# A change to a kernel

A Trainium2 kernel in raw Bass. Each change is traced through the code before it is run; then its result is given, and at the end why.

## The kernel

This version passes the check below. Parts that the changes do not touch are left out, as marked.

~~~python
import concourse.bass as bass
from concourse import mybir
from contextlib import ExitStack
def gated_attention_moe(nc, x, xT, ctxT, wkT, bk, gamma, beta, g_att, g_ffn, rw, w1, w2, wg, wu, wd, out):
    f32 = mybir.dt.float32
    i32 = mybir.dt.int32
    u32 = mybir.dt.uint32
    f16 = mybir.dt.float16
    bf16 = mybir.dt.bfloat16
    ALU = mybir.AluOpType
    ACT = mybir.ActivationFunctionType
    AX = mybir.AxisListType
    P = 128
    T, D = x.shape
    NT = T // P
    HT = NT // 2
    KC = D // P
    C = ctxT.shape[0]
    NBATCH = 4
    TB = T // NBATCH
    E = rw.shape[1]
    TOPK = 2
    F2 = w1.shape[2]
    F = F2 // 2
    FC = F // P
# ... lines 26 to 28 left out
    SCALE = float(D) ** -0.5
    LN_EPS, SIM_EPS = 1e-5, 1e-6
    MAGIC = float(0x5F3759DF)
    H_SCALE = 2.0 ** 11
    LOW = 2.0 ** 11
    EXP = float(2 ** 23)
    x_t = x.rearrange("(t p) d -> p t d", p=P)
    out_t = out[0:T, :].rearrange("(t p) d -> p t d", p=P)
    h_dram = nc.dram_tensor("h_rows", (T + P, D), f32).ap()
    h_t = h_dram[0:T, :].rearrange("(t p) d -> p t d", p=P)
    ctx = ExitStack()
    with ctx:
        def sb(name, shape, dt=f32):
            return ctx.enter_context(nc.sbuf_tensor(name, shape, dt))
        def sem(name):
            return ctx.enter_context(nc.semaphore(name))
        bank = [ctx.enter_context(nc.psum_tensor(f"bank{i}", [P, 512], f32)) for i in range(8)]
        x_sb = sb("x_sb", [P, NT, D])
        xT_sb = sb("xT_sb", [P, KC, T])
        h_sb = xT_sb[:, :, :].rearrange("p k (a d) -> p (k a) d", d=D)
        early = sb("early", [P, 4, T])
# ... lines 50 to 57 stand in the diff
        wg_sb = sb("wg_sb", [P, KC, SI])
        wu_sb = sb("wu_sb", [P, KC, SI])
        wd_sb = sb("wd_sb", [P, SC, D])
        N1, N2 = KC * F2, FC * D
        stage = sb("stage", [P, 2, N1 + N2])
        w1h = sb("w1h", [P, E, KC, F2], f16)
        w1l = sb("w1l", [P, E, KC, F2], f16)
        w2h = sb("w2h", [P, E, FC, D], f16)
        w2l = sb("w2l", [P, E, FC, D], f16)
        warm = sb("warm", [P, 2 * D], bf16)
        zeros = warm[:, :].bitcast(f32)
        ident = sb("ident", [P, P])
        before = sb("before", [P, P], bf16)
        ones = sb("ones", [P, P])
# ... lines 72 to 79 left out
        cmean = sb("cmean", [C, NBATCH])
        kvc_sb = sb("kvc_sb", [P, NT, C])
        stats = sb("stats", [P, NT, 6])
        mvx = sb("mvx", [P, NT, 2])
        mvs = sb("mvs", [P, NT, 2])
        mvh = sb("mvh", [P, NT, 2])
        var = sb("var", [P, NT])
        r_y = sb("r_y", [P, NT])
        r_p = sb("r_p", [P, NT])
        r_q = sb("r_q", [P, NT])
# ... lines 90 to 96 stand in the diff
        einv = sb("einv", [P, NT])
        mid = sb("mid", [P, NT, D])
        z_sb = mid[:, :, :]
        hot_j = mid[:, :, :].rearrange("p t (a j) -> p (t a) j", j=P)
        hT_sb = sb("hT_sb", [P, KC, T])
        spare = xT_sb[:, :, :].rearrange("p k t -> p (k t)")
# ... lines 103 to 125 left out
        slotf = sb("slotf", [P, TOPK * NT])
        sloti = sb("sloti", [P, TOPK * NT], i32)
        posi = sb("posi", [P, 2, TOPK * NT], i32)
        posf = sb("posf", [P, 2, TOPK * NT])
        tab = sb("tab", [P, 2, NB])
        padrow = sb("padrow", [P, NB])
# ... lines 132 to 148 stand in the diff
        yhi = [flat[:, (6 + i) * D:(7 + i) * D] for i in range(3)]
        half = flat[:, 9 * D:14 * D].bitcast(f16)
        xTh = [half[:, (2 * i) * D:(2 * i + 1) * D] for i in range(3)]
        xTl = [half[:, (2 * i + 1) * D:(2 * i + 2) * D] for i in range(3)]
# ... lines 153 to 168 stand in the diff
        aT_done, ah_ready, al_ready, y_done, yhi_ready, y_ready, y_added = (
            sem(n) for n in ("aT_done", "ah_ready", "al_ready", "y_done", "yhi_ready", "y_ready", "y_added"))
        SIM_BANK = (5, 7, 0, 1)
        G_BANK, U_BANK, Y_BANK = (0, 1), (2, 7), (3, 4)
        YB_BANK = (3, 4, 7)
        def sim_of(t):
            return bank[SIM_BANK[t // 2]][:, (t % 2) * D:(t % 2 + 1) * D]
# ... lines 176 to 198 stand in the diff
            sp.dma_start(out[T:T + P, :], zeros).then_inc(sum_out, 16)
            for hf in range(2):
# ... lines 201 to 208 stand in the diff
            sp.wait_ge(h_out, 48)
            sp.wait_ge(sum_out, 48)
            sp.wait_ge(y_added, 16 * NB)
        @block.gpsimd
        def _(pool):
            pool.memset(ctx_sb[C:C + 1, :], 1.0).then_inc(ones_row, 1)
# ... lines 215 to 218 left out
            pool.memset(ones[:, :], 1.0)
# ... lines 220 to 225 left out
            pool.iota(steps[:, :, :], [[0, E], [P, NT]], base=0, channel_multiplier=0,
                      allow_small_or_imprecise_dtypes=True).then_inc(pool_step, 1)
            pool.wait_ge(pool_step, 1)
            pool.affine_select(out=ident[:, :], in_=ident[:, :], compare_op=ALU.not_equal, fill=1.0,
                               base=0, pattern=[[-1, P]], channel_multiplier=1)
            pool.affine_select(out=before[:, :], in_=before[:, :], compare_op=ALU.is_gt, fill=0.0,
# ... lines 232 to 248 stand in the diff
            for b in range(NB):
                if b + 3 < NB:
                    pool.wait_ge(xT_done, b + 1)
                    gather(b + 3)
                pool.wait_ge(y_ready, b + 1)
                if b:
                    pool.wait_ge(y_added, 16 * b)
                pool.indirect_dma_start(out=out, out_offset=bass.IndirectOffsetOnAxis(ap=rows[:, b:b + 1], axis=0),
                                        in_=ysb[b % 3], in_offset=None, compute_op=ALU.add).then_inc(y_added, 16)
# ... lines 258 to 275 stand in the diff
            link(dve.tensor_scalar(cmean[:, :], cmean[:, :], -1.0 / TB, None, ALU.mult))
            for b in range(NBATCH):
                last = dve.tensor_scalar(ctxc_sb[:, b * TB:(b + 1) * TB], ctx_sb[0:C, b * TB:(b + 1) * TB],
                                         cmean[:, b:b + 1], None, ALU.add)
            last.then_inc(ctxc_ready, 1)
            dve.wait_ge(x_in, 16)
            for t in range(NT):
                last = dve.bn_stats(stats[:, t, :], x_sb[:, t, :])
            link(last)
            for t in range(NT):
                last = dve.bn_aggr(mvx[:, t, :], stats[:, t, :])
            link(last)
            link(dve.tensor_scalar(var[:, :], mvx[:, :, 1], LN_EPS, None, ALU.add))
            rsqrt(rx[:, :], var[:, :], 0, NT)
            link(dve.tensor_scalar(rx[:, :], rx[:, :], SCALE, None, ALU.mult))
            for t in range(NT):
                if t % 2 == 0:
                    dve.wait_ge(sim_done, t // 2 + 1)
                last = dve.bn_stats(stats[:, t, :], sim_of(t))
# ... lines 295 to 332 stand in the diff
                for t in range(NT):
                    last = dve.max(top[:, t, :], logit[:, t, :])
                link(last)
                dve.tensor_tensor(dlt[:, :], top[:, :, 1], top[:, :, 0], ALU.subtract).then_inc(dlt_ready, 1)
            def pick():
                for t in range(NT):
# ... lines 339 to 346 left out
                dve.tensor_tensor(picks[:, 0:NT, :], hot_e[:, 0, :, :], hot_e[:, 1, :, :], ALU.add).then_inc(picks_ready, 1)
            def scores():
                dve.wait_ge(edlt_ready, 1)
                link(dve.tensor_scalar(score[:, 0, :], edlt[:, :], 1.0, None, ALU.add))
                link(dve.reciprocal(score[:, 0, :], score[:, 0, :]))
                link(dve.tensor_scalar(score[:, 0, :], score[:, 0, :], tanhs[:, 1:2], None, ALU.mult))
                link(dve.tensor_tensor(score[:, 1, :], score[:, 0, :], edlt[:, :], ALU.mult))
            def starts():
                dve.wait_ge(pre_done, 1)
                link(dve.tensor_copy(pre[:, :, :].rearrange("p t e -> p (t e)"), bank[5][:, 0:(NT + 1) * E]))
                link(dve.tensor_tensor(over[:, :, :], pre[:, NT, :].unsqueeze(2).to_broadcast([P, E, NT]), steps[:, :, :], ALU.is_gt))
                link(dve.tensor_reduce(nblk[:, :], over[:, :, :], AX.X, ALU.add))
                link(dve.tensor_tensor(cum[:, :, :], upto[:, :, :], nblk[:, :].unsqueeze(1).to_broadcast([P, E, E]), ALU.mult))
                link(dve.tensor_reduce(bend[:, :], cum[:, :, :], AX.X, ALU.add))
                link(dve.tensor_tensor(sstart[:, :], bend[:, :], nblk[:, :], ALU.subtract))
                link(dve.tensor_scalar(sstart[:, :], sstart[:, :], float(P), None, ALU.mult))
                link(dve.tensor_tensor(pre[:, 0:NT, :], pre[:, 0:NT, :], sstart[:, :].unsqueeze(1).to_broadcast([P, NT, E]), ALU.add))
            def slots():
# ... lines 365 to 367 left out
                link(dve.tensor_reduce(slotf[:, :], slotp[:, :, :, :].rearrange("p k t e -> p (k t) e"), AX.X, ALU.add))
                link(dve.tensor_copy(sloti[:, :], slotf[:, :]))
                dve.tensor_scalar(posi[:, 0, :], sloti[:, :], P.bit_length() - 1, None, ALU.logical_shift_right)
# ... lines 371 to 384 left out
            def block_experts():
                link(dve.tensor_tensor(bge[:, :, :], iota_b[:, :].unsqueeze(2).to_broadcast([P, NB, E]),
                                       bend[:, :].unsqueeze(1).to_broadcast([P, NB, E]), ALU.is_ge))
                link(dve.tensor_reduce(bexp[:, :], bge[:, :, :], AX.X, ALU.add))
# ... lines 389 to 392 left out
            def slot_rows():
                dve.wait_ge(tab_done, 1)
                link(dve.tensor_copy(tab[:, :, :].rearrange("p a b -> p (a b)"), bank[5][:, 0:2 * NB]))
                link(dve.tensor_scalar(padrow[:, :], tab[:, 0, :], 0.0, row_of[:, 0:1], ALU.is_equal, ALU.mult))
                link(dve.tensor_tensor(padrow[:, :], padrow[:, :], tab[:, 0, :], ALU.subtract))
                dve.tensor_scalar(rows[:, :], padrow[:, :], float(T), None, ALU.add).then_inc(rows_ready, 1)
            def factors():
                for m in range(2):
                    link(dve.tensor_tensor(bnm[:, :, :], bge[:, :, :], nexp[:, m, :].unsqueeze(1).to_broadcast([P, NB, E]), ALU.mult))
                    link(dve.tensor_reduce(bnx[:, m, :], bnm[:, :, :], AX.X, ALU.add))
                dve.tensor_scalar(silu_f[:, :].bitcast(i32), bnx[:, 0, :], 39.0, EXP, ALU.add, ALU.mult)
                dve.tensor_scalar(act_f[:, :].bitcast(i32), bnx[:, 0, :], -EXP, 181.0 * EXP, ALU.mult, ALU.add)
                link(dve.scalar_tensor_tensor(y_x[:, :], bnx[:, 0, :], 2.0, bnx[:, 1, :], ALU.mult, ALU.add))
                link(dve.tensor_scalar(y_x[:, :], y_x[:, :], -81.0, 0.0, ALU.add, ALU.max))
# ... lines 407 to 451 stand in the diff
            def a_low(i):
                dve.wait_ge(ah_ready, i + 1)
                dve.scalar_tensor_tensor(aTl, aTh, -LOW, bank[6][:, :], ALU.mult, ALU.add).then_inc(al_ready, 1)
            def y_sum(i, s, added):
                dve.wait_ge(yhi_ready, i + 1)
                if added is not None:
                    dve.wait_ge(y_added, added)
                dve.scalar_tensor_tensor(ysb[s], bank[YB_BANK[s]][:, D:2 * D], y_fl[:, bass.ds(i, 1)], yhi[s],
                                         ALU.mult, ALU.add).then_inc(y_ready, 1)
# ... lines 461 to 474 left out
                    y_sum(i - 1, u, (i - 3) * 16)
            i = NB - 1
            a_low(i - 1)
            mult(i)
            y_sum(i - 1, (i - 1) % 3, 16 * (i - 3))
            a_low(i)
# ... lines 481 to 495 stand in the diff
            se.wait_ge(kvc_done, 1)
            se.activation(kvc_sb[:, :, :].rearrange("p t c -> p (t c)"), bank[2][:, :], ACT.Copy).then_inc(kvc_ready, 1)
# ... lines 498 to 521 stand in the diff
                    se.activation(h_sb[:, t, :], x_sb[:, t, :], ACT.Identity, bias=offh[:, t:t + 1], scale=rh[:, t:t + 1]).then_inc(h_ready, 1)
            def hT_of(hf):
                for k in range(KC):
                    se.wait_ge(hT_done, hf * KC + k + 1)
                    se.activation(hT_sb[:, k, hf * 512:(hf + 1) * 512], bank[(5, 4)[k]][:, :], ACT.Copy).then_inc(hT_ready, 1)
            normed(0)
            hT_of(0)
            normed(1)
            n_up = 0
# ... lines 531 to 559 stand in the diff
            def y_high(i, s):
                se.wait_ge(y_done, i + 1)
                se.activation(yhi[s], bank[YB_BANK[s]][:, 0:D], ACT.Copy, scale=y_f[:, bass.ds(i, 1)]).then_inc(yhi_ready, 1)
            x_high(0, 0)
            x_high(1, 1)
            se.wait_ge(factors_ready, 1)
# ... lines 566 to 579 left out
        def _(pe):
            pe.wait_ge(warm_ready, 1)
            for n in range(8):
                pe.matmul(bank[7][:, :], warm[:, 0:P], warm[:, :], start=True, stop=True)
            pe.wait_ge(ctx_in, 16)
            pe.wait_ge(wk_in, 32)
            pe.wait_ge(ones_row, 1)
            for n in range(2):
                pe.matmul(bank[n][0:C, :], wk_sb[:, :], ctx_sb[:, n * 512:(n + 1) * 512], start=True, stop=True).then_inc(kvT_done, 1)
            pe.wait_ge(ctxc_ready, 1)
            for t in range(NT):
                last = pe.matmul(bank[2][:, t * C:(t + 1) * C], ctxc_sb[:, t * P:(t + 1) * P], wk_sb[0:C, :], start=True, stop=True)
# ... lines 592 to 594 left out
            for b in range(NBATCH):
                o = bank[3 + b // 2][0:C, (b % 2) * TB:(b % 2 + 1) * TB]
                for k in range(KC):
                    last = pe.matmul(o, kvc_sb[:, b * KC + k, :], xT_sb[:, k, b * TB:(b + 1) * TB], start=(k == 0), stop=(k == KC - 1))
                if b % 2:
                    last.then_inc(oT_done, 1)
            pe.wait_ge(kvT_ready, 2)
            for t in range(NT):
                if t % HT == 0:
                    pe.wait_ge(oT_ready, t // HT + 1)
                b = t * P // TB
# ... lines 606 to 614 stand in the diff
                    tt = hf * HT + t
                    for k in range(KC):
                        last = pe.matmul(bank[3][:, tt * E:(tt + 1) * E], hT_sb[:, k, tt * P:(tt + 1) * P], rw_sb[:, k, :],
                                         start=(k == 0), stop=(k == KC - 1))
                last.then_inc(logit_done, 1)
            def trans_h(hf):
                for t in range(HT):
                    if t == 0 and hf:
                        pe.wait_ge(hT_ready, KC)
                    pe.wait_ge(h_ready, hf * HT + t + 1)
                    for k in range(KC):
                        last = pe.transpose(bank[(5, 4)[k]][:, t * P:(t + 1) * P], h_sb[:, hf * HT + t, k * P:(k + 1) * P], ident[:, :])
                        if t == HT - 1:
                            last.then_inc(hT_done, 1)
            def prefix():
                pe.wait_ge(picks_ready, 1)
                NP = (NT + 1) * E
                pe.matmul(bank[5][:, 0:NP], before[:, :], picks[:, :, :].rearrange("p t e -> p (t e)"), start=True, stop=False)
                for t in range(NT):
                    last = pe.matmul(bank[5][:, (t + 1) * E:NP].rearrange("p (t e) -> p t e", e=E), ones_b[:, :],
                                     picks[:, t:t + 1, :].to_broadcast([P, NT - t, E]), start=False, stop=(t == NT - 1))
                last.then_inc(pre_done, 1)
            def table():
                pe.wait_ge(load_ready, 1)
                for n in range(TOPK * NT):
                    last = pe.matmul(bank[5][:, 0:2 * NB], hot_j[:, n, :], load[:, n, :, :].rearrange("p a b -> p (a b)"),
# ... lines 641 to 647 stand in the diff
            n_up = n_down = 0
            for s, (kind, hf, c) in enumerate(SLOTS):
                if kind == "up":
                    if n_up >= 2:
                        pe.wait_ge(sact_ready, n_up - 1)
                    if n_up == SC:
                        pe.wait_ge(hT_ready, 2 * KC)
                    for w, b in ((wg_sb, bank[G_BANK[n_up % 2]]), (wu_sb, bank[U_BANK[n_up % 2]])):
                        for k in range(KC):
                            last = pe.matmul(b[:, :], w[:, k, c * P:(c + 1) * P], hT_sb[:, k, hf * 512:(hf + 1) * 512],
                                             start=(k == 0), stop=(k == KC - 1))
                    last.then_inc(sup_done, 1)
                    n_up += 1
                else:
                    if c == 0:
                        pe.wait_ge(sact_ready, SC * (hf + 1))
# ... lines 664 to 666 left out
                    for m in range(SC):
                        last = pe.matmul(bank[Y_BANK[n_down % 2]][:, 0:D], saT[:, m, c * P:(c + 1) * P], wd_sb[:, m, :],
                                         start=(m == 0), stop=(m == SC - 1))
                    last.then_inc(sdown_done, 1)
                    n_down += 1
                if s == 0:
                    trans_h(1)
                    router(1)
                if s == 3:
# ... lines 676 to 685 stand in the diff
                pe.wait_ge(xg_in[s], count)
                if i is not None:
                    pe.wait_ge(xl_ready, i)
                for k in range(KC):
                    last = pe.transpose(bank[5][:, k * P:(k + 1) * P], xg[s][:, k * P:(k + 1) * P], ident[:, :])
                last.then_inc(xT_done, 1)
            def up(i, s, e):
                pe.wait_ge(xl_ready, i + 1)
                for side, b, done in ((0, bank[0], gate_done), (1, bank[2], up_done)):
                    for k in range(KC):
                        for x_, w_ in ((xTh, w1h), (xTh, w1l), (xTl, w1h)):
                            last = pe.matmul(b[:, :], x_[s][:, k * P:(k + 1) * P],
                                             w_[:, bass.ds(e, 1), k, side * F:(side + 1) * F].rearrange("p a f -> p (a f)"),
                                             start=(k == 0 and x_ is xTh and w_ is w1h), stop=(k == KC - 1 and x_ is xTl))
                    last.then_inc(done, 1)
            def trans_a(i):
                pe.wait_ge(act_ready, i + 1)
                for c in range(FC):
                    last = pe.transpose(bank[6][:, c * P:(c + 1) * P], act[:, c * P:(c + 1) * P], ident[:, :])
                last.then_inc(aT_done, 1)
            def down(i, s, e, free):
                pe.wait_ge(al_ready, i + 1)
                if free is not None:
                    pe.wait_ge(y_ready, free)
                y = bank[YB_BANK[s]]
                for c in range(FC):
                    for w_ in (w2h, w2l):
                        pe.matmul(y[:, 0:D], aTh[:, c * P:(c + 1) * P], w_[:, bass.ds(e, 1), c, :].rearrange("p a d -> p (a d)"),
                                  start=(c == 0 and w_ is w2h), stop=(c == FC - 1 and w_ is w2l))
                for c in range(FC):
                    last = pe.matmul(y[:, D:2 * D], aTl[:, c * P:(c + 1) * P], w2h[:, bass.ds(e, 1), c, :].rearrange("p a d -> p (a d)"),
                                     start=(c == 0), stop=(c == FC - 1))
                last.then_inc(y_done, 1)
            def expert_of(i):
                return pe.value_load(bexpi[0:1, bass.ds(i, 1)], min_val=0, max_val=E - 1)
            trans_x(None, 0, 16)
            trans_x(1, 1, 16)
            up(0, 0, expert_of(0))
            for i in range(1, 4):
                trans_a(i - 1)
                trans_x(i + 1, (i + 1) % 3, 16 * ((i + 1) // 3 + 1))
                up(i, i % 3, expert_of(i))
                down(i - 1, (i - 1) % 3, expert_of(i - 1), None)
# ... lines 729 to 738 stand in the diff
            down(i - 1, (i - 1) % 3, expert_of(i - 1), i - 3)
            trans_a(i)
            down(i, i % 3, expert_of(i), i - 2)
_PAD = 128
def kernel(x, ctx_512, g_xattn, g_ffn, L0_xattn_W_k, L0_xattn_b_k, L0_xattn_ln_gamma, L0_xattn_ln_beta,
# ... lines 744 to 749 left out
    B, S, D = x.shape
    x2 = np.ascontiguousarray(np.asarray(x).reshape(B * S, D))
    c2 = np.asarray(ctx_512).reshape(B * S, -1)
    ins = {
        "x": x2, "xT": x2.T, "ctxT": c2.T, "wkT": np.asarray(L0_xattn_W_k).T, "bk": L0_xattn_b_k,
        "gamma": L0_xattn_ln_gamma, "beta": L0_xattn_ln_beta, "g_att": g_xattn, "g_ffn": g_ffn,
        "rw": L0_ffn_router_w, "w1": L0_ffn_w1, "w2": L0_ffn_w2, "wg": L0_ffn_w_gate, "wu": L0_ffn_w_up, "wd": L0_ffn_w_down,
    }
    arrays, args = {}, []
    for name, a in ins.items():
# ... lines 760 to 762 left out
    args.append(nc.dram_tensor("out_rows", (B * S + _PAD, D), mb.dt.float32, kind="ExternalOutput").ap())
    gated_attention_moe(nc, *args)
    r = run_bass_kernel_spmd(nc, [arrays], core_ids=[0])
    return r.results[0]["out_rows"][0:B * S].reshape(B, S, D)
~~~

## The check

Each version is built for the chip and then run in the instruction-level simulator with its race detector on. The run must end, and the outputs must be finite and agree with the reference within bounds. A version can fail by a data race, a semaphore race, a deadlock, NaN or inf, wrong values, a read of memory that it has not written, or a refusal by the build. The simulator fills memory that was never written with NaN and refuses most reads of bytes that still belong to an earlier tile.

## Change 1, to the kernel above

~~~diff
--- before.py
+++ after.py
@@ -50,8 +50,8 @@
         ctx_sb, ctxc_sb, kvT_sb, oT_sb = early[0:C + 1, 0, :], early[0:C, 1, :], early[0:C, 2, :], early[0:C, 3, :]
         saT = early[:, :, :].rearrange("p a (b n) -> p (a b) n", n=512)
         wk_sb = sb("wk_sb", [C + 1, C])
-        gam_sb = sb("gam_sb", [P, D])
-        bet_sb = sb("bet_sb", [P, D])
+        gambet = sb("gambet", [P, 2 * D])
+        gam_sb, bet_sb = gambet[:, 0:D], gambet[:, D:2 * D]
         gates = sb("gates", [P, 2])
         tanhs = sb("tanhs", [P, 2])
         rw_sb = sb("rw_sb", [P, KC, E])
@@ -90,7 +90,6 @@
         rx = sb("rx", [P, NT])
         rs = sb("rs", [P, NT])
         rh = sb("rh", [P, NT])
-        off = sb("off", [P, NT])
         offh = sb("offh", [P, NT])
         nmax = sb("nmax", [P, NT])
         esum = sb("esum", [P, NT])
@@ -132,17 +131,18 @@
         rows = sb("rows", [P, NB], i32)
         bexp = sb("bexp", [P, NB])
         bexpi = sb("bexpi", [P, NB], i32)
-        sumsq = sb("sumsq", [P, E, 2])
-        nexp_i = sb("nexp_i", [P, E, 2], i32)
+        sumsq = sb("sumsq", [P, 2, E])
+        nexp_i = sb("nexp_i", [P, 2, E], i32)
         nexp = sb("nexp", [P, 2, E])
-        wscale = sb("wscale", [P, E, 2])
+        wscale = sb("wscale", [P, 2, E])
         bnx = sb("bnx", [P, 2, NB])
         silu_f = sb("silu_f", [P, NB])
         act_f = sb("act_f", [P, NB])
         y_x = sb("y_x", [P, NB])
         y_f = sb("y_f", [P, NB])
         y_fl = sb("y_fl", [P, NB])
-        sg = sb("sg", [P, 512])
+        sg = sb("sg", [P, 512])[:, :]
+        sgs = (sg, gambet[:, :])
         flat = stage[:, :, :].rearrange("p a n -> p (a n)")
         xg = [flat[:, i * D:(i + 1) * D] for i in range(3)]
         ysb = [flat[:, (3 + i) * D:(4 + i) * D] for i in range(3)]
@@ -153,16 +153,19 @@
         aTh = half[:, 6 * D:8 * D]
         aTl = half[:, 8 * D:10 * D]
         ctx_in, wk_in, gate_in, x_in, xT_in, up_in, down_in = (sem(n) for n in ("ctx_in", "wk_in", "gate_in", "x_in", "xT_in", "up_in", "down_in"))
-        raw_in = [sem(f"raw_in{i}") for i in range(2)]
+        raw1_in = [sem(f"raw1_in{i}") for i in range(2)]
+        raw2_in = [sem(f"raw2_in{i}") for i in range(2)]
         consts, pool_step, ones_row, warm_ready = sem("consts"), sem("pool_step"), sem("ones_row"), sem("warm_ready")
         dve_step = sem("dve_step")
         ctxc_ready, kvT_done, kvc_done, kvT_ready, kvc_ready = (sem(n) for n in ("ctxc_ready", "kvT_done", "kvc_done", "kvT_ready", "kvc_ready"))
-        oT_done, oT_ready, sim_done, rs_ready, zn_ready, zg_ready = (sem(n) for n in ("oT_done", "oT_ready", "sim_done", "rs_ready", "zn_ready", "zg_ready"))
+        oT_done, oT_ready, sim_done, rs_ready, zc_ready, zn_ready = (sem(n) for n in ("oT_done", "oT_ready", "sim_done", "rs_ready", "zc_ready", "zn_ready"))
+        x1_ready, x1_stats = sem("x1_ready"), sem("x1_stats")
         tanh_ready, max_ready, exp_ready, rh_ready, h_ready, h_out = (sem(n) for n in ("tanh_ready", "max_ready", "exp_ready", "rh_ready", "h_ready", "h_out"))
         hT_done, hT_ready, logit_done, dlt_ready, edlt_ready = (sem(n) for n in ("hT_done", "hT_ready", "logit_done", "dlt_ready", "edlt_ready"))
         picks_ready, pre_done, load_ready, tab_done, rows_ready, factors_ready = (sem(n) for n in ("picks_ready", "pre_done", "load_ready", "tab_done", "rows_ready", "factors_ready"))
         sup_done, ssilu_ready, sact_ready, sdown_done, sum_ready, sum_out = (sem(n) for n in ("sup_done", "ssilu_ready", "sact_ready", "sdown_done", "sum_ready", "sum_out"))
-        squares_ready, norm_done, scale_ready, high_ready, low_ready = (sem(n) for n in ("squares_ready", "norm_done", "scale_ready", "high_ready", "low_ready"))
+        sq1_ready, norm1_done, scale1_ready, high1_ready, low1_ready = (sem(n) for n in ("sq1_ready", "norm1_done", "scale1_ready", "high1_ready", "low1_ready"))
+        sq2_ready, norm2_done, scale2_ready, high2_ready, low2_ready = (sem(n) for n in ("sq2_ready", "norm2_done", "scale2_ready", "high2_ready", "low2_ready"))
         xg_in = [sem(f"xg_in{i}") for i in range(3)]
         xT_done, xh_ready, xl_ready, gate_done, up_done, silu_ready, act_ready = (
             sem(n) for n in ("xgT_done", "xh_ready", "xl_ready", "gate_done", "up_done", "silu_ready", "act_ready"))
@@ -176,23 +179,36 @@
         SLOTS = []
         for hf in range(2):
             SLOTS += [("up", hf, c) for c in range(SC)] + [("down", hf, t) for t in range(HT)]
-        def prep_at(k, lead):
-            return (k + lead) // 3 if (k + lead) % 3 == 0 and 0 <= (k + lead) // 3 < E else None
+        def prepare(k, *what):
+            for lead, step in what:
+                e, r = divmod(k + lead, 3)
+                if r == 0 and e < E and (e > 0 or (lead <= 0 and step.__name__ != "scale2_of")):
+                    step(e)
         block = ctx.enter_context(nc.Block())
         @block.sync
         def _(sp):
-            def raw(e):
+            def raw1(e):
                 sp.dma_start(stage[:, e % 2, 0:N1].rearrange("p (k f) -> p k f", k=KC),
-                             w1[e].rearrange("(k p) f -> p k f", p=P)).then_inc(raw_in[e % 2], 16)
+                             w1[e].rearrange("(k p) f -> p k f", p=P)).then_inc(raw1_in[e % 2], 16)
+            def raw2(e):
                 sp.dma_start(stage[:, e % 2, N1:].rearrange("p (c d) -> p c d", c=FC),
-                             w2[e].rearrange("(c p) d -> p c d", p=P)).then_inc(raw_in[e % 2], 16)
+                             w2[e].rearrange("(c p) d -> p c d", p=P)).then_inc(raw2_in[e % 2], 16)
             sp.dma_start(ctx_sb[0:C, :], ctxT).then_inc(ctx_in, 16)
+            sp.dma_start(wk_sb[0:C, :], wkT).then_inc(wk_in, 16)
+            sp.dma_start(wk_sb[C:C + 1, :], bk.rearrange("(a n) -> a n", a=1)).then_inc(wk_in, 16)
             sp.dma_start(xT_sb[:, :, :], xT.rearrange("(k p) t -> p k t", p=P)).then_inc(xT_in, 16)
             sp.dma_start(x_sb[:, :, :], x_t).then_inc(x_in, 16)
-            raw(0)
+            sp.dma_start(gates[:, 0:1], g_att.partition_broadcast(P)).then_inc(gate_in, 16)
+            sp.dma_start(gates[:, 1:2], g_ffn.partition_broadcast(P)).then_inc(gate_in, 16)
+            sp.dma_start(gam_sb, gamma.partition_broadcast(P)).then_inc(gate_in, 16)
+            sp.dma_start(bet_sb, beta.partition_broadcast(P)).then_inc(gate_in, 16)
+            sp.dma_start(rw_sb[:, :, :], rw.rearrange("(k p) e -> p k e", p=P)).then_inc(gate_in, 16)
+            raw1(0)
+            raw2(0)
             sp.dma_start(wg_sb[:, :, :], wg.rearrange("(k p) f -> p k f", p=P)).then_inc(up_in, 16)
             sp.dma_start(wu_sb[:, :, :], wu.rearrange("(k p) f -> p k f", p=P)).then_inc(up_in, 16)
-            raw(1)
+            raw1(1)
+            raw2(1)
             sp.dma_start(wd_sb[:, :, :], wd.rearrange("(c p) d -> p c d", p=P)).then_inc(down_in, 16)
             sp.wait_ge(warm_ready, 1)
             sp.dma_start(h_dram[T:T + P, :], zeros).then_inc(h_out, 16)
@@ -201,8 +217,10 @@
                 sp.wait_ge(h_ready, HT * (hf + 1))
                 sp.dma_start(h_t[:, hf * HT:(hf + 1) * HT, :], h_sb[:, hf * HT:(hf + 1) * HT, :]).then_inc(h_out, 16)
             for e in range(2, E):
-                sp.wait_ge(low_ready, e - 1)
-                raw(e)
+                sp.wait_ge(low1_ready, e - 1)
+                raw1(e)
+                sp.wait_ge(low2_ready, e - 1)
+                raw2(e)
             for hf in range(2):
                 sp.wait_ge(sum_ready, HT * (hf + 1))
                 sp.dma_start(out_t[:, hf * HT:(hf + 1) * HT, :], x_sb[:, hf * HT:(hf + 1) * HT, :]).then_inc(sum_out, 16)
@@ -232,17 +250,14 @@
                                base=0, pattern=[[1, P]], channel_multiplier=-1)
             pool.affine_select(out=upto[:, :, :], in_=upto[:, :, :], compare_op=ALU.is_ge, fill=0.0,
                                base=0, pattern=[[1, E], [-1, E]], channel_multiplier=0).then_inc(consts, 1)
-            pool.wait_ge(gate_in, 80)
-            for t in range(NT):
-                pool.wait_ge(zn_ready, t + 1)
-                pool.tensor_tensor(z_sb[:, t, :], z_sb[:, t, :], gam_sb[:, :], ALU.mult).then_inc(zg_ready, 1)
             def gather(b):
                 pool.indirect_dma_start(out=xg[b % 3], out_offset=None, in_=h_dram,
                                         in_offset=bass.IndirectOffsetOnAxis(ap=rows[:, b:b + 1], axis=0)
                                         ).then_inc(xg_in[b % 3], 16)
             pool.wait_ge(h_out, 48)
             pool.wait_ge(rows_ready, 1)
-            pool.wait_ge(low_ready, E)
+            pool.wait_ge(low1_ready, E)
+            pool.wait_ge(low2_ready, E)
             for b in range(3):
                 gather(b)
             pool.wait_ge(sum_out, 48)
@@ -258,18 +273,38 @@
         @block.vector
         def _(dve):
             steps_done = [0]
-            def link(ins):
+            def link(ins, between=()):
                 steps_done[0] += 1
                 ins.then_inc(dve_step, 1)
+                if between:
+                    between.pop(0)()
                 dve.wait_ge(dve_step, steps_done[0])
-            def rsqrt(to, v, a, b):
+            def rsqrt(to, v, a, b, between=()):
                 y, p, q = r_y[:, a:b], r_p[:, a:b], r_q[:, a:b]
-                link(dve.tensor_scalar(y.bitcast(i32), v.bitcast(i32), 1, None, ALU.logical_shift_right))
-                link(dve.tensor_scalar(y.bitcast(i32), y.bitcast(i32), -1.0, MAGIC, ALU.mult, ALU.add))
+                link(dve.tensor_scalar(y.bitcast(i32), v.bitcast(i32), 1, None, ALU.logical_shift_right), between)
+                link(dve.tensor_scalar(y.bitcast(i32), y.bitcast(i32), -1.0, MAGIC, ALU.mult, ALU.add), between)
                 for n in range(3):
-                    link(dve.tensor_tensor(p, y, y, ALU.mult))
-                    link(dve.scalar_tensor_tensor(q, p, -0.5, v, ALU.mult, ALU.mult))
-                    link(dve.scalar_tensor_tensor(to if n == 2 else y, q, 1.5, y, ALU.add, ALU.mult))
+                    link(dve.tensor_tensor(p, y, y, ALU.mult), between)
+                    link(dve.scalar_tensor_tensor(q, p, -0.5, v, ALU.mult, ALU.mult), between)
+                    link(dve.scalar_tensor_tensor(to if n == 2 else y, q, 1.5, y, ALU.add, ALU.mult), between)
+            def scale_of(e, m, norm_done, scale_ready):
+                dve.wait_ge(norm_done, e + 1)
+                link(dve.tensor_scalar(nexp_i[:, m, e:e + 1], bank[6][:, m * E + e:m * E + e + 1].bitcast(i32), 24, None, ALU.logical_shift_right))
+                dve.tensor_copy(nexp[:, m, e:e + 1], nexp_i[:, m, e:e + 1])
+                dve.tensor_scalar(wscale[:, m, e:e + 1].bitcast(i32), nexp_i[:, m, e:e + 1], -EXP, 204.0 * EXP,
+                                  ALU.mult, ALU.add).then_inc(scale_ready, 1)
+            def scale1_of(e):
+                scale_of(e, 0, norm1_done, scale1_ready)
+            def scale2_of(e):
+                scale_of(e, 1, norm2_done, scale2_ready)
+            def low1_of(e):
+                dve.wait_ge(high1_ready, e + 1)
+                dve.scalar_tensor_tensor(w1l[:, e, :, :].rearrange("p k f -> p (k f)"), stage[:, e % 2, 0:N1], wscale[:, 0, e:e + 1],
+                                         w1h[:, e, :, :].rearrange("p k f -> p (k f)"), ALU.mult, ALU.subtract).then_inc(low1_ready, 1)
+            def low2_of(e):
+                dve.wait_ge(high2_ready, e + 1)
+                dve.scalar_tensor_tensor(w2l[:, e, :, :].rearrange("p c d -> p (c d)"), stage[:, e % 2, N1:], wscale[:, 1, e:e + 1],
+                                         w2h[:, e, :, :].rearrange("p c d -> p (c d)"), ALU.mult, ALU.subtract).then_inc(low2_ready, 1)
             dve.memset(warm[:, :], 0.0).then_inc(warm_ready, 1)
             dve.wait_ge(ctx_in, 16)
             link(dve.tensor_reduce(cmean[:, :], ctx_sb[0:C, :].rearrange("c (b j) -> c b j", b=NBATCH), AX.X, ALU.add))
@@ -295,38 +330,58 @@
             link(last)
             for t in range(NT):
                 last = dve.bn_aggr(mvs[:, t, :], stats[:, t, :])
+            link(last)
+            def centred(t):
+                return lambda: dve.scalar_tensor_tensor(z_sb[:, t, :], sim_of(t), mvs[:, t, 0:1], gam_sb,
+                                                        ALU.subtract, ALU.mult).then_inc(zc_ready, 1)
             dve.wait_ge(gate_in, 80)
-            dve.tensor_scalar(bet_sb[:, :], bet_sb[:, :], -1.0, None, ALU.mult)
-            link(dve.tensor_tensor(var[:, :], rx[:, :], rx[:, :], ALU.mult))
-            link(dve.tensor_tensor(var[:, :], var[:, :], mvs[:, :, 1], ALU.mult))
-            link(dve.tensor_scalar(var[:, :], var[:, :], SIM_EPS, None, ALU.add))
-            rsqrt(rs[:, :], var[:, :], 0, NT)
-            link(dve.scalar_tensor_tensor(rs[:, :], rs[:, :], -1.0, rx[:, :], ALU.mult, ALU.mult))
-            dve.scalar_tensor_tensor(off[:, :], rs[:, :], -1.0, mvs[:, :, 0], ALU.mult, ALU.mult).then_inc(rs_ready, 1)
+            between = [centred(t) for t in range(NT)]
+            link(dve.tensor_tensor(var[:, :], rx[:, :], rx[:, :], ALU.mult), between)
+            link(dve.tensor_tensor(var[:, :], var[:, :], mvs[:, :, 1], ALU.mult), between)
+            link(dve.tensor_scalar(var[:, :], var[:, :], SIM_EPS, None, ALU.add), between)
+            rsqrt(rs[:, :], var[:, :], 0, NT, between)
+            assert not between
+            dve.scalar_tensor_tensor(rs[:, :], rs[:, :], -1.0, rx[:, :], ALU.mult, ALU.mult).then_inc(rs_ready, 1)
+            link(dve.tensor_scalar(bet_sb, bet_sb, -1.0, None, ALU.mult))
+            dve.wait_ge(norm2_done, 1)
+            scale1_of(0)
+            scale2_of(0)
             for t in range(NT):
-                dve.wait_ge(zg_ready, t + 1)
-                dve.tensor_tensor_reduce(out=z_sb[:, t, :], in0=z_sb[:, t, :], in1=bet_sb[:, :], scale=1.0, scalar=3.0e38,
+                dve.wait_ge(zn_ready, t + 1)
+                dve.tensor_tensor_reduce(out=z_sb[:, t, :], in0=z_sb[:, t, :], in1=bet_sb, scale=1.0, scalar=3.0e38,
                                          op0=ALU.add, op1=ALU.min, accum_out=nmax[:, t:t + 1]).then_inc(max_ready, 1)
-            for hf in range(2):
-                a, b = hf * HT, (hf + 1) * HT
-                tiles = range(a, b)
-                dve.wait_ge(exp_ready, HT * (hf + 1))
+            def weights(a, b):
+                dve.wait_ge(exp_ready, b)
                 link(dve.reciprocal(einv[:, a:b], esum[:, a:b]))
-                dve.wait_ge(tanh_ready, 1)
                 link(dve.tensor_scalar(einv[:, a:b], einv[:, a:b], tanhs[:, 0:1], None, ALU.mult))
-                for t in tiles:
-                    last = dve.scalar_tensor_tensor(x_sb[:, t, :], z_sb[:, t, :], einv[:, t:t + 1], x_sb[:, t, :],
-                                                    ALU.mult, ALU.add)
-                link(last)
-                for t in tiles:
-                    last = dve.bn_stats(stats[:, t, :], x_sb[:, t, :])
-                link(last)
-                for t in tiles:
+            def attended(t):
+                return lambda: dve.scalar_tensor_tensor(x_sb[:, t, :], z_sb[:, t, :], einv[:, t:t + 1], x_sb[:, t, :],
+                                                        ALU.mult, ALU.add).then_inc(x1_ready, 1)
+            def stats_of(t):
+                def run():
+                    dve.wait_ge(x1_ready, t + 1)
+                    dve.bn_stats(stats[:, t, :], x_sb[:, t, :]).then_inc(x1_stats, 1)
+                return run
+            def norm_factor(a, b, between):
+                dve.wait_ge(x1_stats, b)
+                for t in range(a, b):
                     last = dve.bn_aggr(mvh[:, t, :], stats[:, t, :])
                 link(last)
-                link(dve.tensor_scalar(var[:, a:b], mvh[:, a:b, 1], LN_EPS, None, ALU.add))
-                rsqrt(rh[:, a:b], var[:, a:b], a, b)
+                link(dve.tensor_scalar(var[:, a:b], mvh[:, a:b, 1], LN_EPS, None, ALU.add), between)
+                rsqrt(rh[:, a:b], var[:, a:b], a, b, between)
                 dve.scalar_tensor_tensor(offh[:, a:b], rh[:, a:b], -1.0, mvh[:, a:b, 0], ALU.mult, ALU.mult).then_inc(rh_ready, 1)
+            dve.wait_ge(tanh_ready, 1)
+            weights(0, HT)
+            for t in range(HT):
+                attended(t)()
+            for t in range(HT):
+                stats_of(t)()
+            weights(HT, NT)
+            between = [attended(t) for t in range(HT, NT)] + [stats_of(t) for t in range(HT, NT)]
+            norm_factor(0, HT, between)
+            for rest in between:
+                rest()
+            norm_factor(HT, NT, [])
             def top_two():
                 dve.wait_ge(logit_done, 2)
                 link(dve.tensor_copy(logit[:, :, :].rearrange("p t e -> p (t e)"), bank[3][:, 0:NT * E]))
@@ -407,45 +462,26 @@
                 link(dve.tensor_scalar(y_f[:, :].bitcast(i32), y_x[:, :], 254.0, EXP, ALU.min, ALU.mult))
                 link(dve.tensor_tensor(y_f[:, :], y_f[:, :], tab[:, 1, :], ALU.mult))
                 dve.tensor_scalar(y_fl[:, :], y_f[:, :], 1.0 / LOW, None, ALU.mult).then_inc(factors_ready, 1)
-            def scale_of(e):
-                dve.wait_ge(norm_done, e + 1)
-                link(dve.tensor_scalar(nexp_i[:, e, :], bank[6][:, 2 * e:2 * e + 2].bitcast(i32), 24, None, ALU.logical_shift_right))
-                dve.tensor_copy(nexp[:, :, e], nexp_i[:, e, :])
-                dve.tensor_scalar(wscale[:, e, :].bitcast(i32), nexp_i[:, e, :], -EXP, 204.0 * EXP,
-                                  ALU.mult, ALU.add).then_inc(scale_ready, 1)
-            def low_of(e):
-                dve.wait_ge(high_ready, e + 1)
-                dve.scalar_tensor_tensor(w1l[:, e, :, :].rearrange("p k f -> p (k f)"), stage[:, e % 2, 0:N1], wscale[:, e, 0:1],
-                                         w1h[:, e, :, :].rearrange("p k f -> p (k f)"), ALU.mult, ALU.subtract)
-                dve.scalar_tensor_tensor(w2l[:, e, :, :].rearrange("p c d -> p (c d)"), stage[:, e % 2, N1:], wscale[:, e, 1:2],
-                                         w2h[:, e, :, :].rearrange("p c d -> p (c d)"), ALU.mult, ALU.subtract).then_inc(low_ready, 1)
             routing = {1: [top_two], 2: [pick], 4: [starts], 5: [slots], 6: [scores, loads], 7: [places], 8: [block_experts], 10: [slot_rows]}
             n_up = n_down = 0
             for s, (kind, hf, c) in enumerate(SLOTS):
                 if kind == "up":
                     dve.wait_ge(ssilu_ready, n_up + 1)
-                    dve.tensor_tensor(saT[:, c, :], sg[:, :], bank[U_BANK[n_up % 2]][:, :], ALU.mult).then_inc(sact_ready, 1)
+                    dve.tensor_tensor(saT[:, c, :], sgs[n_up % 2], bank[U_BANK[n_up % 2]][:, :], ALU.mult).then_inc(sact_ready, 1)
                     n_up += 1
                 else:
                     dve.wait_ge(sdown_done, n_down + 1)
                     dve.scalar_tensor_tensor(x_sb[:, n_down, :], bank[Y_BANK[n_down % 2]][:, 0:D], tanhs[:, 1:2], x_sb[:, n_down, :],
                                              ALU.mult, ALU.add).then_inc(sum_ready, 1)
                     n_down += 1
-                e = prep_at(s, 1)
-                if e is not None:
-                    scale_of(e)
-                elif s == 0:
-                    scale_of(0)
-                e = prep_at(s, -1)
-                if e is not None:
-                    low_of(e)
+                prepare(s, (1, scale1_of), (0, scale2_of), (0, low1_of), (-2, low2_of))
                 for stage_ in routing.get(s, []):
                     stage_()
             factors()
             def mult(i):
                 dve.wait_ge(silu_ready, i + 1)
                 dve.wait_ge(up_done, i + 1)
-                dve.scalar_tensor_tensor(act[:, :], bank[2][:, :], act_f[:, bass.ds(i, 1)], sg[:, :], ALU.mult, ALU.mult).then_inc(act_ready, 1)
+                dve.scalar_tensor_tensor(act[:, :], bank[2][:, :], act_f[:, bass.ds(i, 1)], sg, ALU.mult, ALU.mult).then_inc(act_ready, 1)
             def x_low(i, s):
                 dve.wait_ge(xh_ready, i + 1)
                 dve.scalar_tensor_tensor(xTl[s], bank[5][:, 0:D], H_SCALE, xTh[s], ALU.mult, ALU.subtract).then_inc(xl_ready, 1)
@@ -481,15 +517,22 @@
             y_sum(i, i % 3, 16 * (i - 2))
         @block.scalar
         def _(se):
-            se.dma_start(wk_sb[0:C, :], wkT).then_inc(wk_in, 16)
-            se.dma_start(wk_sb[C:C + 1, :], bk.rearrange("(a n) -> a n", a=1)).then_inc(wk_in, 16)
-            se.dma_start(gates[:, 0:1], g_att.partition_broadcast(P)).then_inc(gate_in, 16)
-            se.dma_start(gates[:, 1:2], g_ffn.partition_broadcast(P)).then_inc(gate_in, 16)
-            se.dma_start(gam_sb[:, :], gamma.partition_broadcast(P)).then_inc(gate_in, 16)
-            se.dma_start(bet_sb[:, :], beta.partition_broadcast(P)).then_inc(gate_in, 16)
-            se.dma_start(rw_sb[:, :, :], rw.rearrange("(k p) e -> p k e", p=P)).then_inc(gate_in, 16)
-            se.wait_ge(gate_in, 80)
-            se.activation(tanhs[:, :], gates[:, :], ACT.Tanh).then_inc(tanh_ready, 1)
+            def sq1_of(e):
+                se.wait_ge(raw1_in[e % 2], 16 * (e // 2 + 1))
+                se.activation(w1h[:, e, :, :].rearrange("p k f -> p (k f)"), stage[:, e % 2, 0:N1], ACT.Square,
+                              accum_out=sumsq[:, 0, e:e + 1]).then_inc(sq1_ready, 1)
+            def sq2_of(e):
+                se.wait_ge(raw2_in[e % 2], 16 * (e // 2 + 1))
+                se.activation(w2h[:, e, :, :].rearrange("p c d -> p (c d)"), stage[:, e % 2, N1:], ACT.Square,
+                              accum_out=sumsq[:, 1, e:e + 1]).then_inc(sq2_ready, 1)
+            def high1_of(e):
+                se.wait_ge(scale1_ready, e + 1)
+                se.activation(w1h[:, e, :, :].rearrange("p k f -> p (k f)"), stage[:, e % 2, 0:N1], ACT.Copy,
+                              scale=wscale[:, 0, e:e + 1]).then_inc(high1_ready, 1)
+            def high2_of(e):
+                se.wait_ge(scale2_ready, e + 1)
+                se.activation(w2h[:, e, :, :].rearrange("p c d -> p (c d)"), stage[:, e % 2, N1:], ACT.Copy,
+                              scale=wscale[:, 1, e:e + 1]).then_inc(high2_ready, 1)
             for n in range(2):
                 se.wait_ge(kvT_done, n + 1)
                 se.activation(kvT_sb[:, n * 512:(n + 1) * 512], bank[n][0:C, :], ACT.Copy).then_inc(kvT_ready, 1)
@@ -498,24 +541,19 @@
             for n in range(2):
                 se.wait_ge(oT_done, n + 1)
                 se.activation(oT_sb[:, n * 512:(n + 1) * 512], bank[3 + n][0:C, :], ACT.Copy).then_inc(oT_ready, 1)
-            def squares_of(e):
-                se.wait_ge(raw_in[e % 2], 32 * (e // 2 + 1))
-                se.activation(w1h[:, e, :, :].rearrange("p k f -> p (k f)"), stage[:, e % 2, 0:N1], ACT.Square, accum_out=sumsq[:, e, 0:1])
-                se.activation(w2h[:, e, :, :].rearrange("p c d -> p (c d)"), stage[:, e % 2, N1:], ACT.Square,
-                              accum_out=sumsq[:, e, 1:2]).then_inc(squares_ready, 1)
-            def high_of(e):
-                se.wait_ge(scale_ready, e + 1)
-                se.activation(w1h[:, e, :, :].rearrange("p k f -> p (k f)"), stage[:, e % 2, 0:N1], ACT.Copy, scale=wscale[:, e, 0:1])
-                se.activation(w2h[:, e, :, :].rearrange("p c d -> p (c d)"), stage[:, e % 2, N1:], ACT.Copy,
-                              scale=wscale[:, e, 1:2]).then_inc(high_ready, 1)
-            squares_of(0)
+            se.wait_ge(gate_in, 80)
+            se.activation(tanhs[:, :], gates[:, :], ACT.Tanh).then_inc(tanh_ready, 1)
+            sq1_of(0)
+            sq2_of(0)
             se.wait_ge(rs_ready, 1)
             for t in range(NT):
-                se.activation(z_sb[:, t, :], sim_of(t), ACT.Identity, bias=off[:, t:t + 1], scale=rs[:, t:t + 1]).then_inc(zn_ready, 1)
+                se.wait_ge(zc_ready, t + 1)
+                se.activation(z_sb[:, t, :], z_sb[:, t, :], ACT.Copy, scale=rs[:, t:t + 1]).then_inc(zn_ready, 1)
             for t in range(NT):
                 se.wait_ge(max_ready, t + 1)
                 se.activation(z_sb[:, t, :], z_sb[:, t, :], ACT.Exp, bias=nmax[:, t:t + 1], scale=-1.0,
                               accum_out=esum[:, t:t + 1]).then_inc(exp_ready, 1)
+            high1_of(0)
             def normed(hf):
                 se.wait_ge(rh_ready, hf + 1)
                 for t in range(hf * HT, (hf + 1) * HT):
@@ -531,29 +569,22 @@
             for s, (kind, hf, c) in enumerate(SLOTS):
                 if kind == "up":
                     se.wait_ge(sup_done, n_up + 1)
-                    if n_up:
-                        se.wait_ge(sact_ready, n_up)
-                    se.activation(sg[:, :], bank[G_BANK[n_up % 2]][:, :], ACT.Silu).then_inc(ssilu_ready, 1)
+                    if n_up >= 2:
+                        se.wait_ge(sact_ready, n_up - 1)
+                    se.activation(sgs[n_up % 2], bank[G_BANK[n_up % 2]][:, :], ACT.Silu).then_inc(ssilu_ready, 1)
                     n_up += 1
                 if s == 0:
                     hT_of(1)
                 if s == 2:
                     se.wait_ge(dlt_ready, 1)
                     se.activation(edlt[:, :], dlt[:, :], ACT.Exp).then_inc(edlt_ready, 1)
-                e = prep_at(s, 1)
-                if s == 0:
-                    high_of(0)
-                elif e is not None:
-                    high_of(e)
-                e = prep_at(s, 3)
-                if e is not None:
-                    squares_of(e)
+                prepare(s, (-1, high2_of), (1, high1_of), (3, sq1_of), (2, sq2_of))
             def x_high(i, s):
                 se.wait_ge(xT_done, i + 1)
                 se.activation(xTh[s], bank[5][:, 0:D], ACT.Copy, scale=H_SCALE).then_inc(xh_ready, 1)
             def silu(i):
                 se.wait_ge(gate_done, i + 1)
-                se.activation(sg[:, :], bank[0][:, :], ACT.Silu, scale=silu_f[:, bass.ds(i, 1)]).then_inc(silu_ready, 1)
+                se.activation(sg, bank[0][:, :], ACT.Silu, scale=silu_f[:, bass.ds(i, 1)]).then_inc(silu_ready, 1)
             def a_high(i):
                 se.wait_ge(aT_done, i + 1)
                 se.activation(aTh, bank[6][:, :], ACT.Copy, scale=1.0 / LOW).then_inc(ah_ready, 1)
@@ -606,9 +637,16 @@
                 last = pe.matmul(sim_of(t), oT_sb[:, t * P:(t + 1) * P], kvT_sb[:, b * TB:(b + 1) * TB], start=True, stop=True)
                 if t % 2:
                     last.then_inc(sim_done, 1)
-            def norm(e):
-                pe.wait_ge(squares_ready, e + 1)
-                pe.matmul(bank[6][:, 2 * e:2 * e + 2], ones[:, :], sumsq[:, e, :], start=True, stop=True).then_inc(norm_done, 1)
+            def norm1(e):
+                pe.wait_ge(sq1_ready, e + 1)
+                if e:
+                    pe.wait_ge(scale2_ready, e)
+                pe.matmul(bank[6][:, e:e + 1], ones[:, :], sumsq[:, 0, e:e + 1], start=True, stop=True).then_inc(norm1_done, 1)
+            def norm2(e):
+                pe.wait_ge(sq2_ready, e + 1)
+                if e:
+                    pe.wait_ge(scale1_ready, e + 1)
+                pe.matmul(bank[6][:, E + e:E + e + 1], ones[:, :], sumsq[:, 1, e:e + 1], start=True, stop=True).then_inc(norm2_done, 1)
             def router(hf):
                 pe.wait_ge(hT_ready, KC * (hf + 1))
                 for t in range(HT):
@@ -641,7 +679,8 @@
                                      start=(n == 0), stop=(n == TOPK * NT - 1))
                 last.then_inc(tab_done, 1)
             pe.wait_ge(consts, 1)
-            norm(0)
+            norm1(0)
+            norm2(0)
             trans_h(0)
             router(0)
             pe.wait_ge(up_in, 32)
@@ -676,10 +715,9 @@
                     prefix()
                 if s == 8:
                     table()
-                e = prep_at(s, 2)
-                if e is not None and e > 0:
-                    norm(e)
-            pe.wait_ge(low_ready, E)
+                prepare(s, (2, norm1), (1, norm2))
+            pe.wait_ge(low1_ready, E)
+            pe.wait_ge(low2_ready, E)
             pe.wait_ge(rows_ready, 1)
             pe.wait_ge(sum_ready, NT)
             def trans_x(i, s, count):
@@ -729,10 +767,11 @@
             with pe.Fori(1, (NB - 2) // 3) as j:
                 for u in range(3):
                     i = j * 3 + (u + 1)
+                    e_up, e_down = expert_of(i), expert_of(i - 1)
                     trans_a(i - 1)
                     trans_x(i + 1, (u + 2) % 3, (j + (1 if u == 0 else 2)) * 16)
-                    up(i, (u + 1) % 3, expert_of(i))
-                    down(i - 1, u, expert_of(i - 1), i - 3)
+                    up(i, (u + 1) % 3, e_up)
+                    down(i - 1, u, e_down, i - 3)
             i = NB - 1
             trans_a(i - 1)
             up(i, i % 3, expert_of(i))
~~~

### Trace

1. Hunks in order.
   - `gambet` joins `gam_sb` and `bet_sb`; `off` goes.
   - `sumsq`, `nexp_i`, `wscale` become [P,2,E]; `sgs` pairs `sg` with `gambet`.
   - `raw_in`, `squares`, `norm`, `scale`, `high`, `low` semaphores split per weight; `zc_ready`, `x1_ready`, `x1_stats` are new.
   - `prepare` replaces `prep_at`.
   - Small loads move from the scalar queue to sync; raw loads split.
   - Pool loses the gamma product.
   - Vector: `between` interleaving, `centred`, early `scale1_of(0)`/`scale2_of(0)`, new attended/stats order.
   - Scalar: split squares and highs, z scaled in place.
   - PE: `norm1`, `norm2` on bank 6; `expert_of` loads are hoisted in the loop.

2. Who writes `gam_sb` and `bet_sb` before use? The two sync DMAs belong to five that add 16 each to `gate_in`. Vector and scalar both wait for 80, the full sum, so no partial count passes. PE's `rw_sb` read follows `hT_ready`, which scalar gives after its own 80. `wk_in` still totals 32 from two DMAs. The queue move closes.

3. Does `centred` read finished statistics? `link(last)` now follows the `bn_aggr` loop, so `mvs` is complete. The operation has one PSUM input, `sim_of(t)`, an SBUF pointer scalar and SBUF `gam_sb`; the Trainium skill's PSUM page permits a single PSUM tensor input on VectorE. All operands start at partition 0.

4. Do the eight closures get issued? `between` is a shared list popped once per `link`: three var steps plus rsqrt's 2 + 9 = 11 make 14 chances for 8 items. `assert not between` holds. Each closure adds to `zc_ready`, not `dve_step`, so step counts stay exact. The parameter `t` binds per call.

5. Is the arithmetic kept? Old: z = (sim·rs − rs·mean)·gamma. New: (sim − mean)·gamma, then `ACT.Copy` with `scale=rs[:, t:t + 1]`. The sign stays because rs is still multiplied by −1·rx. Scalar waits `rs_ready` 1 and `zc_ready` t+1 and writes in place; vector waits `zn_ready` t+1 before adding negated beta, itself linked. `nmax` means what it meant.

6. Could PE overwrite a sim bank still being read? Banks 5,7,0,1 are now read by vector, not scalar. `trans_h(0)` writes banks 5 and 4 after `h_ready`, which follows exp, `zn_ready` and all eight `zc_ready`. The up matmuls in 0, 1, 7 come after `router(0)`. No collision there.

7. Attention tail. `weights(0, HT)` waits `exp_ready` 4. Tiles 0–3 are attended, then `stats_of` waits `x1_ready` 1..4. `weights(HT, NT)` waits 8. `norm_factor(0, HT)` waits `x1_stats` 4; just four exist then. The var link and rsqrt give 12 pops for 8 closures: attended 4–7, then stats 4–7, whose `x1_ready` 5..8 come from already issued instructions. `norm_factor(HT, NT)` waits `x1_stats` 8. `r_y`, `var` and `einv` slices are disjoint across halves. Scalar reads x_sb tiles 0–3 only after `rh_ready` 1.

8. `prepare` by hand. Negative sums −1 and −2 have remainders 2 and 1, so nothing runs. Resulting slots:

   | step | slot |
   |---|---|
   | sq1 | 3e−3 |
   | sq2, norm1 | 3e−2 |
   | norm2, scale1, high1 | 3e−1 |
   | scale2, low1 | 3e |
   | high2 | 3e+1 |
   | low2 | 3e+2 |

   For e = 0 only low1 (slot 0), high2 (slot 1), low2 (slot 2) run here. scale1(0), scale2(0), high1(0), the norms and the squares run earlier; the `scale2_of` exclusion prevents a duplicate.

9. Is the last low2 reached? It needs slot 3E−1 to exist. SC and E definitions are left out. The old low sat at 3E−2. The slot list length 2(SC+HT) is even, so only an odd E could have fitted before and not now; saT's eight chunks suggest SC = 8, 24 slots, and E = 8 ends exactly at slot 23.

10. Deadlock in the first trips. Before slots: scalar does sq1(0), sq2(0) ahead of `rs_ready`; PE does both norms; vector waits `norm2_done` 1, then scales. That wait needs only raw loads and constants.
    - Slot 0: scalar sq1(1); vector low1(0), high1(0) already issued.
    - Slot 1: PE norm1(1) needs `sq1_ready` 2 and `scale2_ready` 1. Scalar high2(0), sq2(1).
    - Slot 2: PE norm2(1) needs `scale1_ready` 2 from vector slot 2, which needs silu and PE's up of slot 2, issued before norm2. Scalar high1(1) waits the same. Vector low2(0) needs high2(0).
    - Slot 3: vector scale2(1), low1(1). Scalar sq1(2) waits `raw1_in[0]` 32; sync sent raw1(2) after `low1_ready` 1.

11. Middle and last trips. Slot 4: norm1(2) needs `scale2_ready` 2 (slot 3); sq2(2) needs raw2(2), released by low2(0) at slot 2. For general e, raw1(e) needs low1 at slot 3e−6 and sq1 runs at 3e−3; raw2(e) needs low2 at 3e−4 and sq2 runs at 3e−2. With E = 8, slot 23's low2(7) needs high2(7) of slot 22. Every edge points to an earlier slot, or within a slot runs PE matmul, silu, vector, then norm2 and high1. No cycle.

12. Bank 6 conflicts? Vector reads column e in scale1 and E+e in scale2. norm2(e) waits `scale1_ready` e+1; norm1(e) waits `scale2_ready` e. For e = 0 vector waits `norm2_done` first. `start=True` clears bits, not data, by the PSUM page, so neighbouring columns survive. `trans_a` later follows `low2_ready` E.

13. Stage and weights: raw1(2) overwrites bytes read by sq1(0), high1(0), low1(0); the chain ends in `low1_ready`. One load is in flight per `raw` semaphore, so counts cannot mix. Pool and PE wait for both lows at E before stage is reused.

14. Does the silu pair race? Scalar writes `sgs[n_up % 2]` after `sact_ready` n_up−1, meaning the multiply of n_up−2 is done. At n_up = 1 `gambet` is overwritten; its last vector readers ended with `max_ready` 8, which scalar waited for. The expert silu writes `sg` after `gate_done`, and PE had waited `sact_ready` 2·SC. Closed.

15. Remaining places. N = 1 fp32 moving operand in norm: the skill states no minimum, and it stays within one bank. `e_up`, `e_down` load the same registers' values earlier, after the `rows_ready` wait; order among loads does not matter. `nexp` copies precede a `scale2_ready` increment that vector indirectly awaits through `high2_ready`. `factors` reads them as [P,2,E], unchanged. Space does not grow.

16. Weighing: no fault follows from the printed lines. The riskiest new access is PE's alternating writes to bank 6 beside vector's reads, closed by `pe.wait_ge(scale1_ready, e + 1)` and `pe.wait_ge(scale2_ready, e)`. Residual doubt lies in left-out sizes and the slot order. The forecast is a pass.

Verdict before the run: it passes the check (chance of passing: 86 in 100).

### Result

The version passed the check.

## Why change 1 passed

A near version failed with a data race:

~~~text
PsumBankConflict: PSUM bank conflict (core 0): DVE READ(bank6) and the earlier PE WRITE(bank6) both use PSUM bank 6, partitions 0-31, and nothing orders them: the earlier instruction is PE instruction #36 and engine DVE is only synchronized with PE instructions through #35.
Prior Instruction I-1271 :  PE Matmult wait:S[sq2_ready]>=1 out=[dt.float32@bank6_set+8:[[512, 128], [1, 1]]] in=[dt.float32@sumsq_set+8:[[16, 128], [1, 1]], dt.float32@ones_set:[[128, 128], [1, 128]]] start_tensor_calc=True stop_tensor_calc=True tile_size=(128, 128) tile_position=(0, 0)  update:S[norm2_done]++1
[cut]
~~~

From that version to this one:

~~~diff
--- before.py
+++ after.py
@@ -344,4 +344,5 @@
             dve.scalar_tensor_tensor(rs[:, :], rs[:, :], -1.0, rx[:, :], ALU.mult, ALU.mult).then_inc(rs_ready, 1)
             link(dve.tensor_scalar(bet_sb, bet_sb, -1.0, None, ALU.mult))
+            dve.wait_ge(norm2_done, 1)
             scale1_of(0)
             scale2_of(0)
~~~

The easiest place to break was expert 0 in bank 6. `norm1(0)` and `norm2(0)` are adjacent on PE; they write columns `e` and `E + e` of one bank, across all 128 partitions. `scale1_of(0)` by itself waits only for `norm1_done`, then VectorE reads bank 6. `dve.wait_ge(norm2_done, 1)` holds that read until the second matmul has completed.

The near version differs by that one line. Its message names the pair: a DVE read of bank 6 against PE instruction #36, which waits `sq2_ready` and updates `norm2_done`, with DVE synchronized only through #35. Disjoint columns do not help. The rule, in the message and in the Trainium skill's PSUM page, goes by bank and 32-partition quadrant, not by address; the two agree.

For later experts the line is not needed: `norm2(e)` waits `scale1_ready` e+1 and `norm1(e)` waits `scale2_ready` e, and both reads are linked before those increments.

In the kernel before the change, a single `norm(e)` matmul wrote both columns, and `scale_of` waited for it. The next `norm` came behind `squares_of`, which ScalarE issued after the previous `high_of` had waited for `scale_ready`.

On a chip. No chip run of this version is shown, and a pass in the simulator leaves that open.

The trace in hindsight. Step 12 decided it with "For e = 0 vector waits `norm2_done` first". Step 16 names the two PE waits for later experts as what closes bank 6; it does not repeat the line for expert 0, the one shown by a run to be needed.

Step 10 is false where it says the wait "needs only raw loads and constants". `norm2(0)` also sits behind PE's sim matmuls, and the squares behind `se.wait_ge(gate_in, 80)`. Still no cycle follows.

Step 9 is false where it says that E's definition is left out: `E = rw.shape[1]` is printed, and only that shape's value is not. Steps 9 and 11 rest on assumed values, SC = 8 and E = 8. The message settles E = 8: `bank6_set+8` is column `E + e` at e = 0, and the `sumsq` row is 16 = 2·8. The pass fits 24 slots.

To carry over. When one PSUM-writing matmul is split into two on the same bank, check that the reader of the first result is also ordered against the second write, for the first trip as well as later ones, since disjoint columns of a bank still collide.
